# A change to a kernel

A Trainium2 kernel in Tile. Each change is traced through the code before it is run; then its result is given, and at the end why.

## The inputs

The reference program's inputs, by name, type and shape:

~~~text
x: float32 [4096, 512]
adj: int32 [4096, 4096]
L0_gnn_W: float32 [8, 512, 64]
L0_gnn_a: float32 [8, 128, 1]
L1_gnn_W1: float32 [8, 512, 64]
L1_gnn_a1: float32 [8, 128]
L1_gnn_Wo: float32 [512, 512]
L1_gnn_ao: float32 [1024]
L1_gnn_lin1_w: float32 [512, 1024]
L1_gnn_lin1_b: float32 [1024]
L1_gnn_lin2_w: float32 [1024, 512]
L1_gnn_lin2_b: float32 [512]
~~~

## The kernel

This version passes the check below. Parts that the changes do not touch are left out, as marked.

~~~python
import heapq
import math
from contextlib import ExitStack
import concourse.bass as bass
import concourse.tile as tile
from concourse import mybir
from concourse.bass import ts
from concourse.masks import make_identity
from concourse._compat import with_exitstack
F32 = mybir.dt.float32
BF16 = mybir.dt.bfloat16
I32 = mybir.dt.int32
# ... lines 13 to 17 left out
PSUM = bass.MemoryType.PSUM
DRAM = bass.MemoryType.DRAM
P = 128
N = 4096
F = 512
NT = N // P
NB = 512
NBLK = N // NB
NJ = NB // P
FC = F // P
# ... lines 28 to 31 left out
HF = F // 2
# ... lines 33 to 35 left out
HS = 8
# ... lines 37 to 62 left out
class Part:
    def __init__(self, t):
# ... lines 65 to 96 left out
        assert self.off > 0 and self.chunks[0] + self.chunks[1] >= self.n
    def units(self):
# ... lines 99 to 101 left out
        for _ in range(steps - 1):
            assert a + size <= self.off and b - size >= self.chunks[0]
            out.append(([(a, size), (b - size, size)], list(range(size)), list(range(size, 2 * size))))
            a, b = a + size, b - size
        assert b - a <= GC
# ... lines 107 to 120 left out
def dense_path(
# ... lines 122 to 132 left out
    lin1_w: bass.AP,
    lin1_b: bass.AP,
    lin2_w: bass.AP,
    lin2_b: bass.AP,
    out: bass.AP,
):
    nc = tc.nc
    st0 = Stage("l0", 8, 64, dest_first=False)
# ... lines 141 to 151 left out
    mask_t_d = dram.tile([NBLK, P, NT, NB], I8, name="mask_t_d")
    x1_d = dram.tile([N, F], F32, name="x1_d")
    for st in (st0, st1, st2):
        hs = st.heads
        st.h_d = dram.tile([N, hs * st.width], F32, name=f"h_{st.name}")
        st.d_row = dram.tile([hs * NT, P], F32, name=f"drow_{st.name}")
        st.u_row = dram.tile([hs * NT, P], F32, name=f"urow_{st.name}")
        st.v_row = dram.tile([hs * NT, P], F32, name=f"vrow_{st.name}")
        st.s = const.tile([P, hs, NT], F32, name=f"s_{st.name}")
        st.d = const.tile([P, hs, NT], F32, name=f"d_{st.name}")
        st.d2 = const.tile([P, hs, NT], F32, name=f"d2_{st.name}")
# ... lines 163 to 165 left out
    def load_projection(pool, st, w, a):
# ... lines 167 to 171 left out
        with tc.tile_pool(name=f"wload_{st.name}", bufs=2) as wp:
# ... lines 173 to 181 left out
    def project(sb, ps, st, proj, src, t):
# ... lines 183 to 188 left out
        nc.scalar.copy(xt, pt)
        ph = ps.tile([P, hs, dm], F32, name="ph")
        for c in range(FC):
            nc.tensor.matmul(ph, xt[:, c, :], w_sb[:, c], start=(c == 0), stop=(c == FC - 1))
# ... lines 193 to 198 left out
        nc.scalar.copy(h_sb[:, :, :dm], ph)
# ... lines 200 to 212 left out
    def row_shifts(st, first):
        hs = st.heads
        with tc.tile_pool(name=f"mx_{st.name}", bufs=1) as big, tc.tile_pool(
            name=f"mx2_{st.name}", bufs=2
        ) as sb, tc.tile_pool(name=f"mxp_{st.name}", bufs=2, space=PSUM) as ps:
# ... lines 218 to 277 left out
    def load_mask(pool, stage, b, first):
        tiles = []
        for g in range(NT // MG):
            mk = pool.tile([P, MG, NB], I8, name="mkt", bufs=6 if first else 5)
            if first:
                half = MG // 2
                for i in range(2):
                    lo = g * MG + i * half
                    raw = stage.tile([P, half, NB], I32, name="rawt")
                    nc.sync.dma_start(
                        raw,
                        adj_t[lo * P : (lo + half) * P, ts(b, NB)].rearrange(
# ... lines 290 to 300 left out
    def weights(sb, st, masks, h, b):
        ub = sb.tile([P, NB], F32, name="ub")
        nc.sync.dma_start(ub, row_of(st.u_row, h, b * NB, NB))
        vb = sb.tile([P, NB], F32, name="vb")
        nc.sync.dma_start(vb, row_of(st.v_row, h, b * NB, NB))
        for c in range(0, NT, G):
            lg = sb.tile([P, G, NB], F32, name="lg")
            for i in range(G):
                low = sb.tile([P, NB], F32, name="low")
# ... lines 310 to 315 left out
            pw = sb.tile([P, G, NB], F32, name="pw")
            nc.scalar.activation(pw, lg, AF.Exp)
            yield c, pw
    def elu(sb, t):
        ex = sb.tile([P, F], F32, name="ex")
# ... lines 321 to 336 left out
    def heads_attention(st, first, nxt, proj_of, finish):
        hs, dm, w = st.heads, st.dim, st.width
        with ExitStack() as pools:
            big = pools.enter_context(tc.tile_pool(name=f"big_{st.name}", bufs=1))
            proj = load_projection(big, nxt, *proj_of)
# ... lines 342 to 344 left out
            ps = pools.enter_context(tc.tile_pool(name=f"ps_{st.name}", bufs=1, space=PSUM))
            hsb = load_h(big, st)
            cs = column_sums(big, ps, st, hsb).rearrange("p (h w) -> p h w", h=hs)
            for b in range(NBLK):
                masks = load_mask(sb, sb, b, first)
                num = big.tile([P, NJ, hs, w], F32, name="num")
                for h in range(hs):
                    acc = pacc.tile([w, NB], F32, name="acc")
# ... lines 353 to 361 left out
                    ot = sb.tile([w, NB], F32, name="ot")
                    nc.scalar.copy(ot, acc)
# ... lines 364 to 366 left out
                    nc.scalar.copy(num[:, :, h, :], po[:, :, :w])
                o = big.tile([P, NJ, F], F32, name="o")
# ... lines 369 to 383 left out
                for j in range(NJ):
                    project(sb, ps, nxt, proj, o[:, j, :], b * NJ + j)
    def finish0(sb, o, b):
        for j in range(NJ):
            xr = sb.tile([P, F], F32, name="xr")
            nc.sync.dma_start(xr, x[ts(b * NJ + j, P), :])
            nc.gpsimd.tensor_add(o[:, j, :], o[:, j, :], xr)
        tiles = [o[:, j, :] for j in range(NJ)]
        layernorm(sb, tiles, tiles)
        for j in range(NJ):
            nc.sync.dma_start(x1_d[ts(b * NJ + j, P), :], tiles[j])
    def finish1(sb, o, b):
        for j in range(NJ):
            elu(sb, o[:, j, :])
    with tc.tile_pool(name="pre1", bufs=1) as big, tc.tile_pool(name="pre", bufs=3) as sb, \
            tc.tile_pool(name="prep", bufs=2, space=PSUM) as ps:
        proj = load_projection(big, st0, w0, a0)
        for t in range(NT):
            xr = sb.tile([P, F], F32, name="xr")
            nc.sync.dma_start(xr, x[ts(t, P), :])
            project(sb, ps, st0, proj, xr, t)
    row_shifts(st0, first=True)
    heads_attention(st0, True, st1, (w1, a1), finish0)
    row_shifts(st1, first=False)
    heads_attention(st1, False, st2, (wo, ao), finish1)
    st = st2
    row_shifts(st, first=False)
    with tc.tile_pool(name="big_l2", bufs=1) as big, tc.tile_pool(name="sb_l2", bufs=2) as sb, \
            tc.tile_pool(name="wk_l2", bufs=2) as wk, \
            tc.tile_pool(name="acc_l2", bufs=1, space=PSUM) as pacc, \
# ... lines 414 to 422 stand in the diff
        pb = ps.tile([P, HC], F32, name="pc")
        nc.tensor.transpose(pb, l1b_r, ident[:HC, :HC])
        nc.vector.tensor_copy(l1b, pb)
        l2b = big.tile([P, F], F32, name="l2b")
        nc.sync.dma_start(l2b, lin2_b.partition_broadcast(P))
        pcs = ps.tile([P, FC], F32, name="p1")
        for c in range(FC):
            for k in range(NT):
                nc.tensor.matmul(
                    pcs[:, c : c + 1], hsb[:, k, ts(c, P)], ones[:, :1],
                    start=(k == 0), stop=(k == NT - 1),
                )
        cs = big.tile([P, FC], F32, name="cs")
        nc.vector.tensor_copy(cs, pcs)
        for b in range(NBLK):
            masks = load_mask(sb, None, b, False)
            acc = [pacc.tile([P, NB], F32, name=f"acc{c}") for c in range(FC)]
            total = sb.tile([P, G, NB], F32, name="total")
            for k, pw in weights(wk, st, masks, 0, b):
                for i in range(G):
                    for c in range(FC):
# ... lines 444 to 451 left out
            den = pacc.tile([P, NB], F32, name="den")
            for i in range(G):
                nc.tensor.matmul(den, ones, total[:, i, :], start=(i == 0), stop=(i == G - 1))
            none = sb.tile([P, NB], F32, name="none")
            nc.vector.tensor_scalar(none, den, 0.5, None, op0=OP.is_lt)
            rd = sb.tile([P, NB], F32, name="rd")
            nc.vector.scalar_tensor_tensor(rd, none, float(N), den, op0=OP.mult, op1=OP.add)
            nc.vector.reciprocal(rd, rd)
            ht = big.tile([P, FC, NB], F32, tag="ht", name="ht")
# ... lines 461 to 467 left out
            hid = big.tile([P, HC, NB], F32, name="hid")
            for k in range(HC):
                p1 = ps.tile([P, NB], F32, name="p1")
                for c in range(FC):
                    nc.tensor.matmul(
                        p1, l1w[:, c, ts(k, P)], ht[:, c, :], start=(c == 0), stop=(c == FC - 1)
                    )
                nc.scalar.activation(hid[:, k, :], p1, AF.Relu, bias=l1b[:, k : k + 1])
            y = big.tile([P, NJ, F], F32, tag="ht", name="y")
            for j in range(NJ):
                xr = sb.tile([P, F], F32, name="xr")
                nc.sync.dma_start(xr, x1_d[ts(b * NJ + j, P), :])
                nc.gpsimd.tensor_add(xr, xr, l2b)
                p2 = ps.tile([P, F], F32, name="pc")
                for k in range(HC):
                    nc.tensor.matmul(
                        p2, hid[:, k, ts(j, P)], l2w[:, k, :], start=(k == 0), stop=(k == HC - 1)
# ... lines 485 to 491 left out
def sparse_path(
# ... lines 493 to 504 left out
    lin1_w: bass.AP,
    lin1_b: bass.AP,
    lin2_w: bass.AP,
    lin2_b: bass.AP,
    out: bass.AP,
):
    nc = tc.nc
    pts = parts()
    for n, p in enumerate(pts):
        p.first = sum(q.n for q in pts[:n])
        p.at = sum(q.blocks for q in pts[:n])
# ... lines 516 to 552 left out
    class Stage2:
        def __init__(self, name, heads, dim, dest_first):
            self.name, self.heads, self.dim, self.dest_first = name, heads, dim, dest_first
            self.row = F + heads if heads > 1 else F + 2
            self.part = HF + heads // 2
            self.wide = HF + heads
            self.table = dram.tile([N + 1, self.row], F32, name=f"table_{name}")
# ... lines 560 to 564 left out
    st0 = Stage2("t0", 8, 64, dest_first=False)
    st1 = Stage2("t1", 8, 64, dest_first=True)
    st2 = Stage2("t2", 1, 512, dest_first=True)
    x1_d = dram.tile([N, F], F32, name="sx1_d")
# ... lines 569 to 573 left out
    def load_projection(pool, sb, st, w, a):
        hs, dm = st.heads, st.dim
        st.w = pool.tile([P, FC, 2, st.wide], F32, name=f"sw_{st.name}")
# ... lines 577 to 597 left out
        def sums(side, c, prod):
            d = (side == 1) == st.dest_first
            if hs > 1:
                nc.vector.tensor_reduce(
                    by_head(st.w[:, c])[:, :, :, dm] if d else st.w[:, c, :, st.part :],
# ... lines 603 to 612 left out
    def turn_in(sb, ps, st, src, t):
        pt = ps.tile([P, FC, P], F32, name="pt", tag="ph")
# ... lines 615 to 622 left out
    def project_half(ps, st, columns, j, n=P):
        ph = ps.tile([P, st.wide], F32, name="ph")
        for c in range(FC):
            nc.tensor.matmul(ph[:n], columns(c), st.w[:, c, j], start=(c == 0), stop=(c == FC - 1))
        return ph
    def project_in(ps, st, columns, n=P):
        return [project_half(ps, st, columns, j, n) for j in range(2)]
    def part_out(st, hrow, ph, j, t, n=P):
        hs = st.heads
        part = HF + hs // 2 if hs > 1 else HF + j
        at = j * st.part if hs > 1 else 1 + j * HF
        nc.scalar.copy(hrow[:n, at : at + part], ph[:n, :part])
        if t < NT:
            m = hs // 2 if hs > 1 else 1 - j
            if m:
                nc.scalar.copy(st.s[:, t, j * m : (j + 1) * m], ph[:, st.wide - m :])
    def project_out(sb, st, halves, t, n=P):
        hs = st.heads
        hrow = sb.tile([P, F + HS], F32, name="hrow")[:n, : st.row]
        if hs == 1:
            nc.scalar.copy(hrow[:, 0:1], ones[:n])
        for j, ph in enumerate(halves):
            part = HF + hs // 2 if hs > 1 else HF + j
            at = j * st.part if hs > 1 else 1 + j * HF
            nc.scalar.copy(hrow[:, at : at + part], ph[:n, :part])
        nc.sync.dma_start(st.table[t * P : t * P + n, :], hrow)
        st.hrow = hrow
        if t < NT:
            for j, ph in enumerate(halves):
                m = hs // 2 if hs > 1 else 1 - j
                if m:
                    nc.scalar.copy(st.s[:, t, j * m : (j + 1) * m], ph[:, st.wide - m :])
    def split_s(sb, st, lo, n):
        shape = [P, n, 2, st.heads]
        s2 = sb.tile([P, 8, 2, HS], F32, name="s2")[:, :n, :, : st.heads]
        nc.vector.tensor_tensor(
            s2,
            st.s[:, lo : lo + n, None, :].to_broadcast(shape),
            half[:, None, :, None].to_broadcast(shape),
            op=OP.mult,
        )
        part = st.s3[:, lo : lo + n]
        nc.vector.tensor_copy(part[:, :, :, 0, :], s2)
        nc.vector.tensor_sub(s2, s2, part[:, :, :, 0, :])
        nc.vector.tensor_copy(part[:, :, :, 1, :], s2)
        nc.vector.tensor_sub(part[:, :, :, 2, :], s2, part[:, :, :, 1, :])
    def row_of_s(diag, ps, st):
        per = min(st.heads, 4)
        for lo in range(0, st.heads, per):
            for h in range(per):
                nc.scalar.activation(diag[:, lo + h], ident, AF.Copy, scale=st.s[:, 0, lo + h : lo + h + 1])
# ... lines 674 to 686 stand in the diff
            if lo < hi:
                nc.vector.tensor_reduce(rest[:, i], st.xparts[:, :, lo:hi], AX.X, OP.add)
            else:
                nc.vector.memset(rest[:, i], 0.0)
        nc.vector.tensor_add(rest[:, 0], rest[:, 0], rest[:, 1])
        nc.vector.tensor_scalar_mul(rest[:, 0], rest[:, 0], 1.0 / N)
        halves = project_in(ps, st, lambda c: rest[:, 0, c : c + 1], 1)
        mrow = pool.tile([1, F + HS], F32, name="mrow")[:, : st.row]
        if st.heads == 1:
            nc.scalar.copy(mrow[:, 0:1], ones[:1])
        for j, ph in enumerate(halves):
            part = HF + st.heads // 2 if st.heads > 1 else HF + j
            at = j * st.part if st.heads > 1 else 1 + j * HF
            nc.scalar.copy(mrow[:, at : at + part], ph[:1, :part])
        return mrow
    def finish_mean(ps, st, mrow):
        lo = 0 if st.heads > 1 else 1
        mid = st.row // 2
        for a, b in ((lo, mid), (mid, st.row)):
            pm = ps.tile([P, st.wide], F32, name="ph")
            nc.tensor.matmul(pm[:1, : b - a], share, st.hrow[:, a:b], start=True, stop=True)
            nc.vector.tensor_add(mrow[:, a:b], mrow[:, a:b], pm[:1, : b - a])
        nc.sync.dma_start(st.table[N : N + 1, :], mrow)
    def edge_constants(big):
# ... lines 711 to 736 left out
        before = big.tile([P, P], F32, name="before")
# ... lines 738 to 742 left out
        after = big.tile([P, P], F32, name="after")
# ... lines 744 to 749 left out
        for i, (key, value) in enumerate((
# ... lines 751 to 754 left out
        def by_parts(name, of, rows=slice(0, P), rest=None):
            out_ = big.tile([P, len(pts)], F32, name=name)
            if rest is not None:
# ... lines 758 to 770 left out
        rooms = {
            "n": by_parts("room_n", lambda p: 2 * p.chunks[0] * P),
            "all": by_parts("room", lambda p: p.n * P),
# ... lines 774 to 776 left out
    class Clock:
        def __init__(self):
            self.now, self.due, self.count, self.spare, self.idle = 0.0, [], 0, 0.0, []
        def later(self, delay, fn, *args):
            self.count += 1
            heapq.heappush(self.due, (self.now + delay, self.count, fn, args))
        def tick(self, cost):
            end = self.now + cost
            self.spare = min(self.spare + 1.5 * cost, 4.0)
            while True:
                if self.due and self.due[0][0] <= end:
                    at, _, fn, args = heapq.heappop(self.due)
                    self.now = max(self.now, at)
                    fn(*args)
                elif self.idle and self.spare > 0 and self.idle[0][0] <= end:
                    at, cost_, fn, args = self.idle.pop(0)
                    self.now = max(self.now, at)
# ... lines 794 to 797 left out
            self.now = end
    def find_edges(big, sb, ps, pk, constants, clock, between):
        frac, places, iota_e, iota_k, row1, own_b, before, values, mids, ends_at, rooms = constants
# ... lines 801 to 809 left out
        heavy = [v for v, p in enumerate(pts) if p.t < 8]
        light = [v for v, p in reversed(list(enumerate(pts))) if p.t >= 8]
# ... lines 812 to 815 left out
        assert sorted(turns_) == list(range(nv))
        tiles = []
# ... lines 818 to 840 left out
        def fill(i):
# ... lines 842 to 845 left out
            for j in [a] + list(range((a // KW + 1) * KW, b, KW)):
                e, w = min(b, (j // KW + 1) * KW), j // KW
                out_ = key[:, j - w0_ : e - w0_]
                ways = [(half_b, sgs[pts[v].t, 0]), (ident_b, sgs[pts[v].t, 1])]
                for i_, (of, sg) in enumerate(ways):
                    nc.tensor.matmul(out_, of, sg[:, j % HW : j % HW + e - j], start=(i_ == 0), stop=False)
                nc.tensor.matmul(out_, places[:, w], frac[:, j % KW : j % KW + e - j], start=False, stop=True)
            clock.spare -= 1.29 * (b - a) / 1024
        def front(v, lst):
# ... lines 855 to 885 left out
            clock.later(2.2, middle, v, qs, lim, off)
        def middle(v, qs, lim, off):
            if comparing:
                return clock.later(0.3, middle, v, qs, lim, off)
# ... lines 890 to 894 left out
            clock.spare -= 0.3
# ... lines 896 to 906 left out
            nc.scalar.copy(rhs[:, :, : k + 1], q2)
# ... lines 908 to 910 left out
            def compare():
                nc.vector.tensor_scalar(here, far, lim[:, 1:2], None, op0=OP.is_lt)
                comparing.remove(v)
                for lo in range(0, p.n, per):
                    clock.later(0.5 + 1e-3 * wide, queue, v, rhs, rest, lo, per)
                yield 0.07 + wide / 960
            clock.later(1.0 + 1e-3 * wide, side.insert, 0, compare())
        waiting, using, side, comparing = [], [], [], []
# ... lines 919 to 923 left out
        def back(v, rhs, rest, lo, per):
# ... lines 925 to 932 left out
            for block, groups, chunks in blocks_in(p, lo, m):
                for of, w in ((rhs, k + 2), (rest, k + 1)):
                    if last:
                        nc.tensor.matmul(*last, start=False, stop=False)
                    clock.spare -= 0.11
# ... lines 938 to 940 left out
            nc.scalar.copy(nl[:, cs], pl[:, :, k + 1])
            clock.later(1.6, pick, v, lo, per, pl)
        def settle(lo, hi):
            if lo == hi:
                return
            assert found.issuperset(range(lo, hi))
# ... lines 947 to 964 left out
        def picks(v, lo, per, pl):
# ... lines 966 to 980 left out
            if waiting:
                clock.later(0.4, back, *waiting.pop(0))
# ... lines 983 to 986 left out
        def step():
            one = side.pop(0)
            cost = next(one, None)
            if cost is not None:
                side.append(one)
                clock.tick(cost)
# ... lines 993 to 1034 left out
        for g, (v, _, a, _) in enumerate(windows):
# ... lines 1036 to 1061 left out
        for n, v in enumerate(turns_):
# ... lines 1063 to 1068 left out
            for cost in maxima(v, cand):
                clock.tick(cost)
# ... lines 1071 to 1074 left out
        while side or clock.due or clock.idle:
            if side:
                step()
            else:
                clock.spare = 1.0
                clock.tick(0.5)
        settle_all()
        assert settled[0] == settled[1]
# ... lines 1083 to 1091 left out
        nc.vector.tensor_tensor(full, pt[:1], rooms["all"][:1], op=OP.is_gt)
# ... lines 1093 to 1095 left out
    def doubt(sb, st):
        rd = st.rd.rearrange("p t h -> p (t h)")
        ok = sb.tile([P, F], F32, name="ex")[:, : NT * st.heads]
# ... lines 1099 to 1103 left out
    def blocks_in(p, lo, m):
        out = []
        for i in range(p.blocks):
            mine = [(g, c - lo) for g, c in enumerate((i, p.off + i)) if i < p.chunks[g] and lo <= c < lo + m]
            if len(mine) == 2:
                out.append((i, slice(0, 2), slice(mine[0][1], mine[1][1] + 1, p.off)))
            elif mine:
# ... lines 1111 to 1113 left out
    class Unit:
# ... lines 1115 to 1119 left out
        def cut(self, m):
            (first, n), = self.runs
            one = Unit(self.t, [(first, m)], [[k for k in slots if k < m] for slots in self.slots])
            two = Unit(self.t, [(first + m, n - m)], [[k - m for k in slots if k >= m] for slots in self.slots])
            one.first, two.last = self.first, self.last
            return [one, two]
# ... lines 1126 to 1134 left out
    def units_of(order):
        units = []
        for t in order:
            if t == 0:
                steps = math.ceil(NT / GC)
                cuts = [NT * i // steps for i in range(steps + 1)]
                units += [Whole(a, b) for a, b in zip(cuts, cuts[1:])]
                continue
            own = [
                Unit(t, [(p.first + i, n) for i, n in runs], slots)
                for p in pts if p.t == t for runs, *slots in p.units()
            ]
            own[0].first = own[-1].last = True
            units += own
        return units
# ... lines 1150 to 1152 left out
    class Attention:
        def __init__(self, st, gp, wk, pacc, ps, sb=None):
            self.st, self.gp, self.wk, self.pacc, self.ps, self.sb = st, gp, wk, pacc, ps, sb
            self.s, self.ls, self.acc, self.seen = {}, {}, {}, {}
        def gather(self, u):
            u.g = self.gp()
            if u.t == 0:
                nc.gpsimd.dma_start(
                    u.g[:, : u.n, : self.st.row],
# ... lines 1162 to 1164 left out
            for k, c in enumerate(u.chunks):
                nc.gpsimd.indirect_dma_start(
                    out=u.g[:, k, : self.st.row],
# ... lines 1168 to 1173 left out
        def spread(self, t):
# ... lines 1175 to 1200 left out
            for cut in cuts[:-1]:
                collect(*scores(*cut))
# ... lines 1203 to 1210 left out
        def spread_all(self, both, turns):
            st = self.st
            for i, some in enumerate(turns):
                lo, hi = some[0].first, some[-1].first + some[-1].n
                pss = self.ps.tile([P, F], F32, name="pss", tag=("px", "py")[i])[:, : 3 * (hi - lo)]
# ... lines 1216 to 1235 left out
        def scores(self, u):
# ... lines 1237 to 1241 left out
            d = by_head(u.g[:, : u.n])[:, :, :, DM] if hs > 1 else u.g[:, : u.n, F + 1 : self.st.row]
# ... lines 1243 to 1260 left out
        def weights_of_first(self, u):
            d = u.g[:, : u.n, F + 1]
# ... lines 1263 to 1270 left out
        def add_first(self, u):
            if u.first:
                self.acc[0] = self.pacc.tile([P, 2, F], F32, name="acc")
            for k in range(u.n):
                for j, (a, b) in enumerate(((0, HF + 1), (HF + 1, F + 1))):
# ... lines 1276 to 1282 left out
        def scale(self, u):
# ... lines 1284 to 1290 left out
            node = {k: nl[:, c : c + 1] for k, c in enumerate(u.chunks)}
            seen, left = self.seen[u.t]
            todo, at = [], 0
            for g, slots in enumerate(u.slots):
                of_g = iota_n[:, g * HN : (g + 1) * HN]
                if hs > 1 and slots:
                    k, n_ = slots[0], len(slots)
                    c = u.chunks[k]
                    assert u.chunks[k : k + n_] == list(range(c, c + n_))
# ... lines 1300 to 1306 left out
                for i, k in enumerate(slots):
# ... lines 1308 to 1320 left out
        def sum(self, u):
# ... lines 1322 to 1324 left out
            if u.first:
                self.acc[u.t] = self.pacc.tile([P, 2, F], F32, name="acc")
            acc, part = self.acc[u.t], self.st.part
            if hs > 1:
                halves = u.g[:, :n].rearrange("p n (j w) -> p (n j) w", j=2)
                ways = [(acc[:, j, :part], lambda k, j=j: halves[:, 2 * k + j]) for j in range(2)]
            else:
                ways = [
                    (acc[:, 0, : HF + 1], lambda k: u.g[:, k, : HF + 1]),
                    (acc[:, 1, 1 : HF + 1], lambda k: u.g[:, k, HF + 1 : F + 1]),
                ]
            for m in sorted({x[0] for x in todo}):
                for out_, rows in ways:
# ... lines 1338 to 1342 left out
        def inverse(self, sb, t):
            rd = self.st.rd[:, t]
            if self.st.heads > 1:
                nc.vector.reciprocal(
                    rd.rearrange("p (j h) -> p j h", j=2), by_head(self.acc[t][:, :, : self.st.part])[:, :, :, DM]
# ... lines 1348 to 1350 left out
        def normal(self, sb, t, o=None):
            if o is None:
                o = sb.tile([P, F], F32, name="o")
            acc, rd = self.acc.pop(t), self.st.rd[:, t]
            if self.st.heads > 1:
                shape = [P, 2, HS // 2, DM]
                nc.vector.tensor_tensor(
                    o.rearrange("p (j h w) -> p j h w", j=2, w=DM),
                    by_head(acc[:, :, : self.st.part])[:, :, :, :DM],
# ... lines 1360 to 1367 left out
    class First:
        def __init__(self, at, sb, pacc, turns):
            self.at, self.st, self.sb, self.pacc, self.turns = at, at.st, sb, pacc, turns
            self.total = sb.tile([P, 2, at.st.part], F32, name="total0", bufs=1)
# ... lines 1372 to 1374 left out
        def ask(self):
            while self.asked < min(self.summed + DW, NT):
                rows = self.rows[self.asked] = self.sb.tile([P, F + HS], F32, name="rows0", bufs=DW)
# ... lines 1378 to 1380 left out
        def make(self, step=0):
# ... lines 1382 to 1388 left out
            d8 = self.sb.tile([P, HS], F32, name="d8", bufs=2)
            w = self.w[b] = self.sb.tile([P, HS, P], F32, name="w0", bufs=DW)
            nc.scalar.activation(d8, d, AF.Copy, scale=0.8)
            nc.scalar.activation(d, d, AF.Exp, scale=0.2)
            for h in range(HS):
                nc.scalar.activation(w[:, h], self.st.s_row[:, h], AF.Exp, scale=0.8, bias=d8[:, h : h + 1])
            for h in range(HS):
                nc.scalar.activation(rows[:, h, :DM], rows[:, h, :DM], AF.Copy, scale=rows[:, h, DM : DM + 1])
        def sort_out(self):
# ... lines 1398 to 1402 left out
            nc.vector.scalar_tensor_tensor(
                w, w, 1.0, mask0[:, self.turns[b], None, :].to_broadcast([P, HS, P]), op0=OP.max, op1=OP.mult
            )
        def add(self, n):
            acc = self.acc = self.pacc.tile([P, 2, F], F32, name="acc")
            lo, hi = self.summed, min(self.summed + n, self.sorted)
            self.summed = hi
            for b in range(lo, hi):
                rows, w = self.rows.pop(b), self.w.pop(b)
                for j in range(2):
                    for k in range(HS // 2):
                        h = j * HS // 2 + k
                        nc.tensor.matmul(
                            acc[:, j, k * HD : (k + 1) * HD], w[:, h], rows[:, h * HD : (h + 1) * HD],
                            start=(b == lo and k == 0), stop=(b == hi - 1 and k == HS // 2 - 1),
# ... lines 1418 to 1420 left out
        def take(self):
            if self.acc is None:
                return
            part = self.acc[:, :, : self.st.part]
            if self.begun:
                nc.vector.tensor_copy(self.total, part)
            else:
                nc.vector.tensor_add(self.total, self.total, part)
# ... lines 1429 to 1431 left out
    def elu(sb, o):
        ex = sb.tile([P, F], F32, name="ex")
        nc.scalar.activation(ex, o, AF.Relu, scale=-1.0)
        nc.scalar.activation(ex, ex, AF.Exp, scale=-1.0)
        return lambda: nc.vector.scalar_tensor_tensor(o, ex, -1.0, o, op0=OP.add, op1=OP.max)
    def layernorm(sb, y):
        bs = sb.tile([P, 6], F32, name="bs")
        nc.vector.bn_stats(bs, y)
        mv = sb.tile([P, 2], F32, name="mv")
        nc.vector.bn_aggr(mv, bs)
        rs = sb.tile([P, 2], F32, name="rstd")
        lg, r = rs[:, 0:1], rs[:, 1:2]
        nc.scalar.activation(lg, mv[:, 1:2], AF.Ln, bias=eps)
        nc.scalar.activation(r, lg, AF.Exp, scale=-0.5)
        def rest():
            nc.vector.scalar_tensor_tensor(lg, mv[:, 1:2], EPS, r, op0=OP.add, op1=OP.mult)
            nc.vector.scalar_tensor_tensor(lg, lg, -0.5, r, op0=OP.mult, op1=OP.mult)
            nc.vector.scalar_tensor_tensor(r, lg, 1.5, r, op0=OP.add, op1=OP.mult)
            nc.vector.tensor_scalar(y, y, mv[:, 0:1], r, op0=OP.subtract, op1=OP.mult)
        return rest
    def heads_layer(gp, wk, sb, pp, st, nxt, fetch, finish, clear):
        many = [t for i in range(8) for t in (2 + i, NT // 2 - i)][: NT // 2 - 1]
        order = [t for pair in zip(range(NT - 1, NT // 2, -1), many) for t in pair] + [1]
# ... lines 1455 to 1460 stand in the diff
                tc.tile_pool(name=f"hq_{st.name}", bufs=2, space=PSUM, reuse_waits="tile") as ps, \
                tc.manual_schedule():
            at = Attention(st, gp, wk, pacc, one, whole)
# ... lines 1464 to 1471 stand in the diff
                at.gather(u)
            for t in order[:2]:
                extra[t] = fetch(t)
            for _ in range(DW):
                first.make()
                first.sort_out()
            first.add(DW)
            first.take()
            for t in order[:2]:
                at.spread(t)()
            at.weights(units[0])
            def divide_first():
                at.inverse(sb, 0)
                o = at.normal(sb, 0, spare())
                finish(o, 0, extra.pop(0))()
                return norm, 0, o, lambda: None
            def spare():
                return first.sb.tile([P, F + HS], F32, name="rows0", bufs=DW)[:, :F]
            def divide(t):
                at.inverse(sb, t)
                o = at.normal(sb, t)
                return norm, t, o, finish(o, t, extra.pop(t))
            def norm(t, o, rest):
                rest()
                xt = turn_in(pp, ps, nxt, o, t)
                return project, t, xt
            def project(t, xt):
                return rows, t, project_in(ps, nxt, lambda c: xt[:, c, :])
            def rows(t, halves):
                project_out(pp, nxt, halves, t)
                out_.add(t)
                if t == 0:
                    return row, 0
                lo, n = next((lo, n) for lo, n in groups if lo <= t < lo + n)
                return (split, lo, n) if out_.issuperset(range(lo, lo + n)) else None
            def row(t):
                row_of_s(first.sb.tile([P, HS, P], F32, name="w0", bufs=DW), ps, nxt)
            def split(lo, n):
                split_s(pp, nxt, lo, n)
            def run(of):
                mine = [way for way in ways if way[0] is of]
                for way in ([w for w in mine if w[1] != 0] or mine)[:1]:
                    ways.remove(way)
                    nxt_ = of(*way[1:])
                    if nxt_:
                        ways.append(nxt_)
            ways, out_, resting = [], set(), None
            for i, u in enumerate(units):
                pos = order.index(u.t)
                spread = None
# ... lines 1522 to 1527 stand in the diff
                if i > 0:
                    first.make(i)
                held = None
                at.scale(u)
                first.take()
                if taken:
                    first.add(DB)
                    held = divide(order[pos - 1]) if pos > 0 else None
                    if first.summed == NT:
                        extra[0] = fetch(0, spare())
                        resting = i + 2
# ... lines 1539 to 1553 stand in the diff
                elif u.first and pos > 0:
                    ways.append((divide, order[pos - 1]))
                    run(divide)
                if i == resting:
# ... lines 1558 to 1565 stand in the diff
                    if of is rows and len(out_) == NT:
                        finish_mean(ps, nxt, mrow)
    late = layers.enter_context(tc.tile_pool(name="late", bufs=1, side="right"))
    st0.s_row = st1.s_row = late.tile([P, HS, P], F32, name="s_row")
    with ExitStack() as pools:
        big = pools.enter_context(tc.tile_pool(name="eb", bufs=1))
        sb = pools.enter_context(tc.tile_pool(name="es", bufs=2))
        ps = pools.enter_context(tc.tile_pool(name="ep", bufs=1, space=PSUM))
        pp = pools.enter_context(tc.tile_pool(name="eq", bufs=2, space=PSUM))
        pk = pools.enter_context(tc.tile_pool(name="ek", bufs=2, space=PSUM))
        constants = edge_constants(big)
        clock = Clock()
        xsum = big.tile([P, F], F32, name="xsum")
        def weigh(steps, gap, lag):
            for i, make in enumerate(steps):
                clock.later(i * gap, lambda make=make: clock.later(lag, make()))
        xrs = {}
        def ask0(t):
            if t < NT:
                xrs[t] = sb.tile([P, F], F32, name="xr")
                nc.sync.dma_start(xrs[t], x[ts(t, P), :])
        def turn0(t):
            xr = xrs.pop(t)
            pt = pp.tile([P, FC, P], F32, name="pt", tag="ph")
            for c in range(FC):
                nc.tensor.transpose(pt[:, c, :], xr[:, ts(c, P)], ident)
            xt = sb.tile([P, FC, P], F32, name="xt")
# ... lines 1593 to 1602 stand in the diff
            if j == 0:
                clock.idle.append((clock.now + 0.5, 1.95, half0, (t, xt, 1)))
        def out0(t, ph, j):
            if j == 0:
                clock.hrow = sb.tile([P, F + HS], F32, name="hrow")
            part_out(st0, clock.hrow, ph, j, t)
            if j == 0:
                return
            nc.sync.dma_start(st0.table[ts(t, P), :], clock.hrow)
            if t % 8 == 7:
                clock.later(0.5, split_s, sb, st0, t - 7, 8)
# ... lines 1614 to 1620 stand in the diff
            raw = sb.tile([P, 8, P], I32, name="raw0", bufs=1)
            nc.sync.dma_start(raw, adj_t[c * 8 * P : (c + 1) * 8 * P, 0:P].rearrange("(c p) n -> p c n", p=P))
            clock.later(4.0, lambda: nc.vector.tensor_scalar(mask0[:, ts(c, 8)], raw, 0.5, None, op0=OP.is_gt))
        def between(n):
            if n in (6, 9, 12, 15):
                mask_of_0((n - 6) // 3)
            if n < 0:
                clock.later(5.0, weigh, load_projection(big, sb, st0, w0, a0), 1.4, 2.8)
                clock.later(12.0, ask0, 0)
                clock.later(12.0, ask0, 1)
                clock.idle.append((clock.now + 18.0, 0.95, turn0, (0,)))
            if n == 14:
                steps = load_projection(late, sb, st1, w1, a1)
                clock.later(20.0, weigh, steps, 4.0, 3.0)
            if n == 22:
                steps = load_projection(late, sb, st2, wo, ao)
                clock.later(20.0, weigh, steps, 4.0, 3.0)
        find_edges(big, sb, ps, pk, constants, clock, between)
    keep = ctx.enter_context(tc.tile_pool(name="lk", bufs=GT, reuse_waits="tile"))
    wk = ctx.enter_context(tc.tile_pool(name="lw", bufs=3, reuse_waits="tile"))
    sb = ctx.enter_context(tc.tile_pool(name="ls", bufs=2, reuse_waits="tile"))
    pp = layers.enter_context(tc.tile_pool(name="lp", bufs=2, side="right", reuse_waits="tile"))
    more = layers.enter_context(tc.tile_pool(name="lg", bufs=GB - GT, side="right", reuse_waits="tile"))
    whole = layers.enter_context(tc.tile_pool(name="lf", bufs=1, side="right", reuse_waits="tile"))
    turns = [0]
    def gp():
        turns[0] += 1
        return (keep if (turns[0] - 1) % GB < GT else more).tile([P, GC, F + HS], F32, name="g")
    def fetch0(t, xr=None):
        if xr is None:
            xr = sb.tile([P, F], F32, name="xr", bufs=3)
# ... lines 1652 to 1658 left out
            nc.sync.dma_start(x1_d[ts(t, P), :], o)
        return rest
    heads_layer(gp, wk, sb, pp, st0, st1, fetch0, finish0, True)
    heads_layer(gp, wk, sb, pp, st1, st2, lambda t, xr=None: None, lambda o, t, _: elu(sb, o), False)
    with tc.tile_pool(name="ta", bufs=2, space=PSUM, reuse_waits="tile") as pacc, \
            tc.tile_pool(name="tp", bufs=1, space=PSUM, reuse_waits="tile") as ps, tc.manual_schedule():
        few = NT - 12
        blocks = [[NT - 1, NT - 2], [NT - 3, NT - 4], [NT - 5, NT - 6, NT - 10, NT - 11]]
        blocks += [[1 + b, few // 2 - b, few // 2 + 1 + b, few - b] for b in range(few // NJ)]
        blocks.insert(4, [NT - 9, 0, NT - 8, NT - 7])
        assert sorted(sum(blocks, [])) == list(range(NT))
        order = [t for block in blocks for t in block]
        units = units_of(order)
        units[:1] = units[0].cut(2)
        at = Attention(st2, lambda: keep.tile([P, GC, F + HS], F32, name="g"), wk, pacc, ps)
        for u in units[:GT]:
            at.gather(u)
        middle = next(i for i, p in enumerate(pts) if 2 * p.first >= total)
        at.spread_all(scores2, [pts[middle:], pts[:middle]])
        layers.close()
        big = at.sb = ctx.enter_context(tc.tile_pool(name="tb", bufs=1, side="right", reuse_waits="tile"))
        l1b_r = big.tile([HC, P], F32, name="sl1b_r")
        nc.sync.dma_start(l1b_r, lin1_b.rearrange("(c p) -> c p", p=P))
        l1w = big.tile([P, FC, HID], F32, name="sl1w")
        nc.sync.dma_start(l1w, lin1_w.rearrange("(c p) o -> p c o", p=P))
        l2w = big.tile([P, HC, F], F32, name="sl2w")
        nc.sync.dma_start(l2w, lin2_w.rearrange("(c p) o -> p c o", p=P))
        l2b = big.tile([P, F], F32, name="sl2b")
        nc.sync.dma_start(l2b, lin2_b.partition_broadcast(P))
        hts, hids, rights, lefts, ready, open_, prepared = {}, {}, {}, {}, [], [], [None, None]
        def fold(t):
            o = at.normal(sb, t)
            elu(sb, o)()
            return o
        def turn(t, o):
            b = next(b for b, block in enumerate(blocks) if t in block)
            j, nb = blocks[b].index(t), len(blocks[b])
            if j == 0:
                while any(r[0] in firsts and r[1] == b - 2 for r in ready):
                    piece()
                hts[b] = big.tile([P, FC, NB], F32, name="sht", bufs=2)
            pt = ps.tile([P, FC, P], F32, name="pt")
            for c in range(FC):
                nc.tensor.transpose(pt[:, c, :], o[:, ts(c, P)], ident)
            nc.scalar.copy(hts[b][:, :, ts(j, P)], pt)
            if j == nb - 1:
                size = NB // (nb * HN)
                if nb > 2 and not prepared[0]:
                    prepared[0] = 1
                    ready.append((sums_of_l1w,))
                if nb == 2:
# ... lines 1710 to 1730 left out
        def bank(name):
            return ps.tile([P, NB], F32, name=name, tag=name)
# ... lines 1733 to 1747 left out
        def sums_of_l1w():
            rest, prepared[0] = left_sums(
                *(l1w[:, ts(i, 2), ts(j, NB)] for j in range(2) for i in range(2)), ("l1s1", "l1s2", "l1s4"), [P, 2, NB]
            )
            rest()
        def sums_of_l2w():
            prepared[1] = right_sums(
                *(l2w[:, ts(i, 4), ts(j, HF)] for i in range(2) for j in range(2)), ("l2t1", "l2t2", "l2t4"), [P, 4, HF]
# ... lines 1756 to 1760 left out
        def product1(out_, i, own, ks):
            a, b = prepared[0][i - 1], own["right"][i - 1]
            out_ = out_.rearrange("p (k n) -> p k n", k=len(ks))
            for m, k in enumerate(ks):
# ... lines 1765 to 1775 left out
        def relu(to, src, ks, lo):
            for m, k in enumerate(ks):
# ... lines 1778 to 1781 left out
        def plain(b, ks):
            if ks[0] == 0:
                hids[b] = big.tile([P, HC, NB], F32, name="shid")
            for i, k in enumerate(ks):
                n = len(blocks[b]) * P
                p1 = bank(("px", "py")[i])[:, :n]
                for c in range(FC):
                    nc.tensor.matmul(
                        p1, l1w[:, c, ts(k, P)], hts[b][:, c, :n], start=(c == 0), stop=(c == FC - 1)
# ... lines 1791 to 1794 left out
        def first1(b, ks, own):
            if ks[0] == 0:
                hids[b] = big.tile([P, HC, NB], F32, name="shid")
                shape = [P, 2, NB // 2]
# ... lines 1799 to 1804 left out
            def rest():
                own["u1"] = big.tile([P, NB], F32, name="u1")
                nc.scalar.copy(own["u1"], x_)
# ... lines 1808 to 1813 left out
        def first2(b, ks, own):
# ... lines 1815 to 1817 left out
            def rest():
                own["u2"], own["u4"] = big.tile([P, NB], F32, name="u2"), big.tile([P, NB], F32, name="u4")
# ... lines 1820 to 1844 left out
        def load(b, r, own, i):
            own[i] = xr = big.tile([P, F], F32, name="xr2") if i else sb.tile([P, F], F32, name="xr", bufs=3)
            nc.sync.dma_start(xr, x1_d[ts(blocks[b][i * len(blocks[b]) // 2 + r], P), :])
        def second1(b, r, own):
# ... lines 1849 to 1853 left out
            def rest():
                if r == 0:
                    rest_()
                own["u1"] = big.tile([P, NB], F32, name="u1")[:, :HF]
                nc.scalar.copy(own["u1"], x_[:, :HF])
# ... lines 1859 to 1862 left out
        def second2(b, r, own):
# ... lines 1864 to 1867 left out
            def rest():
                own["u2"], own["u4"] = (big.tile([P, NB], F32, name=n)[:, :HF] for n in ("u2", "u4"))
# ... lines 1870 to 1893 left out
                store(b, len(blocks[b]) // 2 + r, own[1])
            open_.append(rest)
        firsts = plain, first1, first2, first3, first4
        at.weights(units[0])
        l1b = big.tile([P, HC], F32, name="sl1b")
        def size_of(u):
            return u.n if u.t else 2 * u.n
        pace = {t: 0.0 for t in blocks[0]}
        for last, block in zip(blocks, blocks[1:]):
            chunks = sum(size_of(u) for u in units if u.t in block)
            pace.update((t, 4 * len(last) / chunks) for t in block)
        due, folded = 0.0, None
        for i, u in enumerate(units):
            if i == 2:
                pb = ps.tile([P, HC], F32, name="pt")
                nc.tensor.transpose(pb, l1b_r, ident[:HC, :HC])
                nc.vector.tensor_copy(l1b, pb)
            pos = order.index(u.t)
            if folded:
                turn(*folded)
                folded = None
            if i in (8, 12):
# ... lines 1916 to 1921 stand in the diff
            if i + GT < len(units):
                at.gather(units[i + GT])
            close()
            if u.first and pos > 0:
                folded = order[pos - 1], fold(order[pos - 1])
            due = min(due + size_of(u) * pace[u.t], 5.0)
            while due >= 1 and ready:
                due -= 1
                piece()
        if folded:
            turn(*folded)
        at.inverse(sb, order[-1])
        turn(order[-1], fold(order[-1]))
        doubt(sb, st2)
        piece()
        nc.vector.tensor_scalar(worst[:, 0:1], worst[:, 0:1], 1.0, None, op0=OP.is_ge)
        pf = ps.tile([P, FC, P], F32, name="pt")
        nc.tensor.matmul(pf[:1, 0, 0:1], worst[:, 0:1], ones, start=True, stop=True)
        nc.vector.tensor_copy(flag, pf[:1, 0, 0:1])
        while ready:
            piece()
# ... lines 1943 to 1959 left out
def kernel(**inputs):
# ... lines 1961 to 1964 left out
    host = {
# ... lines 1966 to 1974 left out
        "lin1_w": given["L1_gnn_lin1_w"],
        "lin1_b": given["L1_gnn_lin1_b"],
        "lin2_w": given["L1_gnn_lin2_w"],
# ... lines 1978 to 1987 left out
    args.append(nc.dram_tensor("out_0_dram", (N, F), F32, kind="ExternalOutput").ap())
# ... lines 1989 to 1992 left out
~~~

## The check

Each version is built for the chip and then run in the instruction-level simulator with its race detector on. The run must end, and the outputs must be finite and agree with the reference within bounds. A version can fail by a data race, a semaphore race, a deadlock, NaN or inf, wrong values, a read of memory that it has not written, or a refusal by the build. The simulator fills memory that was never written with NaN and refuses most reads of bytes that still belong to an earlier tile. Tile gives a tile its slot at its first write; tiles of one tag take their slots in the order in which the code first writes them, while other ready work may be reordered; a deadlock over slots is found when the kernel is built.

## Change 1, to the kernel above

~~~diff
--- before.py
+++ after.py
@@ -414,9 +414,7 @@
             tc.tile_pool(name="ps_l2", bufs=1, space=PSUM) as ps:
         hsb = load_h(big, st)
         l1w = big.tile([P, FC, HID], F32, name="l1w")
-        nc.sync.dma_start(l1w, lin1_w.rearrange("(c p) o -> p c o", p=P))
         l2w = big.tile([P, HC, F], F32, name="l2w")
-        nc.sync.dma_start(l2w, lin2_w.rearrange("(c p) o -> p c o", p=P))
         l1b_r = big.tile([HC, P], F32, name="l1b_r")
         nc.sync.dma_start(l1b_r, lin1_b.rearrange("(c p) -> c p", p=P))
         l1b = big.tile([P, HC], F32, name="l1b")
@@ -674,13 +672,14 @@
             pr = ps.tile([P, 4, P], F32, name="pr", tag="ph")[:, :per]
             nc.tensor.matmul(pr, ones_w, diag[:, lo : lo + per], start=True, stop=True)
             nc.scalar.copy(st.s_row[:, lo : lo + per], pr)
-    def project_mean(sb, ps, st, xsum):
+    def project_mean(sb, ps, st, xsum, mrow):
         pm = ps.tile([P, FC], F32, name="pm", tag="ph")
         for c in range(FC):
             nc.tensor.matmul(pm[:, c : c + 1], xsum[:, ts(c, P)], share, start=True, stop=True)
         mean = sb.tile([P, FC], F32, name="mean")
         nc.scalar.copy(mean, pm)
-        project_out(sb, st, project_in(ps, st, lambda c: mean[:, c : c + 1], 1), NT, 1)
+        for j, ph in enumerate(project_in(ps, st, lambda c: mean[:, c : c + 1], 1)):
+            nc.scalar.copy(mrow[:, j * st.part : (j + 1) * st.part], ph[:1, : st.part])
     def mean_of_all_but(pool, ps, st, t):
         rest = pool.tile([P, 2, FC], F32, name="rest_mean")
         for i, (lo, hi) in enumerate(((0, t), (t + 1, NT))):
@@ -1455,6 +1454,7 @@
         assert sorted(order) == list(range(1, NT))
         units = units_of(order)
         units[-1:] = units[-1].cut(units[-1].n - 2)
+        units[:1] = units[0].cut(2)
         groups = [(1, 1), (2, 6), (8, 8), (16, 8), (24, 8)]
         with tc.tile_pool(name=f"ha_{st.name}", bufs=2, space=PSUM, reuse_waits="tile") as pacc, \
                 tc.tile_pool(name=f"hp_{st.name}", bufs=1, space=PSUM, reuse_waits="tile") as one, \
@@ -1464,8 +1464,7 @@
             extra = {}
             if clear:
                 for _ in range(GB):
-                    g = gp().rearrange("p k f -> p (k f)")
-                    nc.vector.memset(g, 0.0)
+                    nc.vector.memset(gp().rearrange("p k f -> p (k f)").bitcast(BF16), 0.0)
             first = First(at, whole, pacc, order[:-1] + [0, 1])
             first.ask()
             for u in units[:GB]:
@@ -1522,6 +1521,7 @@
                 if u.first and pos + 2 < NT - 1:
                     spread = at.spread(order[pos + 2])
                     extra[order[pos + 2]] = fetch(order[pos + 2])
+                run(project)
                 if i + 1 < len(units):
                     at.weights(units[i + 1])
                 taken = u.first and first.sorted - first.summed >= min(DB, NT - first.summed) > 0
@@ -1539,15 +1539,11 @@
                 at.sum(u)
                 if i + GB < len(units):
                     at.gather(units[i + GB])
-                run(project)
+                run(row)
+                late_split = [way for way in ways if way[0] is split]
                 run(rows)
                 if first.sorted < first.made - 1 or first.made == NT:
                     first.sort_out()
-                run(split)
-                run(row)
-                if i == len(units) - 2:
-                    assert all(way[0] is split for way in ways)
-                    mrow = mean_of_all_but(pp, ps, nxt, u.t)
                 run(norm)
                 if held:
                     ways.append(held)
@@ -1558,8 +1554,13 @@
                     ways.append(divide_first())
                 if spread:
                     spread()
+                if late_split:
+                    run(split)
             assert resting and resting < len(units) - 4
+            assert all(way[0] is split for way in ways)
             ways.append((divide, order[-1]))
+            run(divide)
+            mrow = mean_of_all_but(pp, ps, nxt, order[-1])
             while ways:
                 for of in (project, rows, row, split, norm, divide):
                     run(of)
@@ -1593,10 +1594,15 @@
             nc.scalar.copy(xt, pt)
             if t == 0:
                 nc.gpsimd.tensor_copy(xsum, xr)
-            else:
+            elif t < NT - 1:
                 nc.gpsimd.tensor_add(xsum, xsum, xr)
+            if t == NT - 2:
+                clock.idle.append((clock.now + 2.0, 2.3, mean_of_most, ()))
             ask0(t + 2)
             clock.idle.append((clock.now + 2.0, 1.95, half0, (t, xt, 0)))
+        def mean_of_most():
+            clock.mrow = sb.tile([1, F + HS], F32, name="mrow", bufs=1)[:, : st0.row]
+            project_mean(sb, pp, st0, xsum, clock.mrow)
         def half0(t, xt, j):
             ph = project_half(pp, st0, lambda c: xt[:, c, :], j)
             clock.later(1.5, out0, t, ph, j)
@@ -1614,7 +1620,8 @@
             if t == 0:
                 clock.later(1.0, row_of_s, sb.tile([P, HS, P], F32, name="diag", bufs=1), pp, st0)
             if t == NT - 1:
-                clock.later(2.0, project_mean, sb, pp, st0, xsum)
+                st0.hrow = clock.hrow
+                clock.later(0.5, lambda: finish_mean(pp, st0, clock.mrow))
             else:
                 clock.idle.append((clock.now, 0.95, turn0, (t + 1,)))
         def mask_of_0(c):
@@ -1916,6 +1923,10 @@
                 doubt(sb, st0 if i == 8 else st1)
             if i + 1 < len(units):
                 at.weights(units[i + 1])
+            if i < 2:
+                nc.scalar.dma_start(l1w[:, ts(i, 2)], lin1_w[ts(i, F // 2), :].rearrange("(c p) o -> p c o", p=P))
+            elif i < 4:
+                nc.scalar.dma_start(l2w[:, ts(i - 2, 4)], lin2_w[ts(i - 2, NB), :].rearrange("(c p) o -> p c o", p=P))
             if u.first and pos > 0:
                 at.inverse(sb, order[pos - 1])
             at.add(u)
~~~

### Trace

1. The hunks, in order.
- a. `dense_path`: the `dma_start` calls into `l1w` and `l2w` (pool `big_l2`) are removed; both `tile()` calls stay.
- b. `project_mean` takes `mrow` and copies two PSUM halves into it in place of `project_out`.
- c. `heads_layer`: `units[0]` is cut at 2.
- d. The clearing memset runs on a `BF16` view of the `g` tiles.
- e. `run(project)` moves ahead of `at.weights`; `run(row)` moves ahead of `run(rows)`; `split` runs last, under `late_split`.
- f. `mean_of_all_but` moves after the loop, behind `run(divide)`.
- g. `xsum` leaves out tile 31; `mean_of_most` is queued at `t == 30`, with a new tile `mrow`, `bufs=1`.
- h. `out0` at tile 31 sets `st0.hrow` and calls `finish_mean`.
- i. Last sparse loop: four ScalarE-queue DMAs into `l1w` and `l2w`, trips 0 to 3.

2. Hunk a: who writes the dense `l1w` and `l2w` now? The names are locals of `dense_path`, made by `big.tile([P, FC, HID], F32, name="l1w")` and `big.tile([P, HC, F], F32, name="l2w")`. The printed code from there to the block loop writes `l1b_r`, `pb`, `l1b`, `l2b`, `pcs` and `cs` only. The DMAs of hunk i sit at lines 1927 and 1929, in `sparse_path`, where `l1w` is the tile `name="sl1w"` of pool `tb`. That is another tile in another function. Lines 444 to 451 and 461 to 467 are left out; they lie inside the block loop, and the removed lines were the loads of these weights in the passing version.

3. The readers stay. For `b = 0, k = 0, c = 0`, `nc.tensor.matmul(p1, l1w[:, c, ts(k, P)], ht[:, c, :], ...)` takes `l1w[:, 0, 0:128]` as its stationary operand. For `j = 0, k = 0` the second matmul takes `l2w[:, 0, :]`. The same holds for `b = 4` and `b = 7`. No printed line writes either tile before these reads or after them. Tile gives a tile its slot at its first write, so these two tiles have readers and no write from which a slot could come. The waits Tile drew from the removed DMAs to these matmuls go with them.

4. Is this met when the kernel is built or only when it runs? Lines 1943 to 1959, which call the two paths, are left out. The printed code has `worst` turned into `flag` at the end of `sparse_path` (`nc.vector.tensor_copy(flag, pf[:1, 0, 0:1])`), after `doubt` on each stage, which marks the dense path as a fallback chosen on the device. A branch on a device value needs both sides traced and scheduled at build time. On that reading the dense matmuls need not execute for the check's input, yet they must be scheduled, and their operand has no slot. If the builder accepts such operands and the dense path executes, the read of unwritten bytes is met at run time, later than the build.

5. Hunk i: are the new loads well formed? `l1w` is `[P, 4, HID]`; `ts(i, 2)` gives chunks 0:2 and 2:4; `lin1_w[ts(i, 256), :]` gives rows 0:256 and 256:512, which rearrange to 2 chunks each. `sums_of_l2w` uses `ts(i, 4)` for `i` in 0, 1, so `HC = 8`; `lin2_w[ts(i - 2, 512), :]` gives 4 chunks each. Shapes agree, dtypes are both `F32`, and a plain copy from the ScalarE queue is legal. The earlier `nc.sync.dma_start(l1w, ...)` and `nc.sync.dma_start(l2w, ...)` on `sl1w` and `sl2w` are still there, so each byte is written twice with the same values. The Trainium skill, DMA: Bandwidth & Descriptors, warns that two DMAs are ordered only through the first one's completion semaphore; Tile tracks write-after-write on a tile and emits that wait. Cost only.

6. Hunks b, g, h: does the mean row still add up? `st0.part = 256 + 4 = 260`, `st0.row = 520`, `st0.wide = 264`. The copies fill `mrow[:, 0:260]` and `mrow[:, 260:520]` from `ph[:1, :260]`, the whole row. `xsum` holds tiles 0 to 30, its last add issued in `turn0(30)` before `mean_of_most` is queued. `finish_mean` with `lo = 0`, `mid = 260` adds `share` against `st.hrow[:, 0:260]` and `[:, 260:520]`, width 260 within 264. The definition of `share` is left out; it already serves both functions as the per-row weight. The projection is linear, so 31 tiles plus tile 31 give the full mean.

7. Is `clock.mrow` set before it is read? The idle list is popped from the front: `mean_of_most`, then `half0(30, 0)`, and `turn0(31)` is queued only from `out0(30, ·, 1)`. `finish_mean` follows `out0(31, ·, 1)`, where both halves of `clock.hrow` are written. PSUM tag `ph` in `pp` has 2 slots: `pm` is released by the copy to `mean`, and the two halves then take both slots. A `ph` from an earlier `half0` whose `out0` is still 1.5 ahead could hold a slot. `half0(29, ·, 1)` has had its `out0` before `turn0(30)`, and `pt` of tile 30 is copied at once, so none is pending.

8. Hunk d. A float32 row of `GC * 520` elements becomes twice as many bf16 elements in SBUF; zero bits are zero in both types, and every byte is covered.

9. Hunk c. `Unit.cut` unpacks `(first, n), = self.runs`, so it needs one run with `n > 2`. The first tile is `order[0] = 31`, the same tile whose first unit the last layer already cuts with `units[0].cut(2)`. `units_of` builds it identically in both places, so the unpacking holds.

10. Hunks e and f. Within one trip the order is now project, row, rows, norm, divide, split. A tile divided on trip i is normed on i+1, projected on i+2 and written out on i+3. The two `ph` halves therefore stay open across `run(row)` of the next trip and `run(norm)` of their own, and both take tag `ph` with 2 slots. `turn_in` in `norm` asks for `pt` with `tag="ph"`. On trip i+2, project fills both slots and `run(rows)` follows in the same trip, since `rows` was appended before it; so the write-out is on i+2, correcting the count above, and `norm` finds free slots. `run(row)` sits between project and rows: if row 0 is pending on a trip that also projects another tile, `pr` needs a third slot while both halves await later ScalarE copies. That would be a slot deadlock; it depends on unit counts in left-out lines and is possible only. The new `assert all(way[0] is split ...)` depends on the same counts. `mean_of_all_but` with `t = 1` reads `xparts` columns 0:1 and 2:32, all normed if that assert holds.

11. Weighing. The certain fault is in steps 2 and 3: dense `l1w` and `l2w` are read and never written, on every schedule. With slots given at the first write, it is expected to surface while the dense branch is built, before any simulation. The slot deadlock and the assert of step 10 are possible only. A run-time read of unwritten memory ranks second, and a pass needs the builder to accept operands without slots in a branch that is not taken. The forecast is a refusal by the build.

Verdict before the run: the build refuses it (chance of passing: 22 in 100).

### Result

The version deadlocked.

~~~text
DeadlockException: Deadlock detected!
Tile rows0_9529 (needed by I-9530, InstDMACopy from kernel.py::1377) is waiting for a slot of tag 'rows0' (without tag= or offset=, a tile's tag is its name) of pool 'lf' (bufs=4); all of that tag's slots are held by rows0_9336, rows0_9338, rows0_9340, rows0_9342.
Tile pr_9107 (needed by I-9108, InstMatmult from kernel.py::673) is waiting for a slot of tag 'ph' of pool 'hq_t0' (bufs=2); all of that tag's slots are held by ph_9066, ph_9071.
If the tiles on a line above must be live at the same time, raise bufs= for their tag or give some of them another tag.
  line 2000, in kernel: with tile.TileContext(nc) as tc:
~~~

## Trying a fix

Step 10 found it: pr_9107 (line 673, `row`) lacks a ph slot, held by ph_9066 and ph_9071 until `rows`. rows0_9529 likely waits downstream. `run(row)` must follow `run(rows)`. Step 2's slip is mended too: the loads removed belong in the sparse path, not the dense.

~~~diff
--- before.py
+++ after.py
@@ -415,5 +415,7 @@
         hsb = load_h(big, st)
         l1w = big.tile([P, FC, HID], F32, name="l1w")
+        nc.sync.dma_start(l1w, lin1_w.rearrange("(c p) o -> p c o", p=P))
         l2w = big.tile([P, HC, F], F32, name="l2w")
+        nc.sync.dma_start(l2w, lin2_w.rearrange("(c p) o -> p c o", p=P))
         l1b_r = big.tile([HC, P], F32, name="l1b_r")
         nc.sync.dma_start(l1b_r, lin1_b.rearrange("(c p) -> c p", p=P))
@@ -1540,7 +1542,7 @@
                 if i + GB < len(units):
                     at.gather(units[i + GB])
-                run(row)
                 late_split = [way for way in ways if way[0] is split]
                 run(rows)
+                run(row)
                 if first.sorted < first.made - 1 or first.made == NT:
                     first.sort_out()
@@ -1688,7 +1690,5 @@
         nc.sync.dma_start(l1b_r, lin1_b.rearrange("(c p) -> c p", p=P))
         l1w = big.tile([P, FC, HID], F32, name="sl1w")
-        nc.sync.dma_start(l1w, lin1_w.rearrange("(c p) o -> p c o", p=P))
         l2w = big.tile([P, HC, F], F32, name="sl2w")
-        nc.sync.dma_start(l2w, lin2_w.rearrange("(c p) o -> p c o", p=P))
         l2b = big.tile([P, F], F32, name="sl2b")
         nc.sync.dma_start(l2b, lin2_b.partition_broadcast(P))
~~~

Once `rows` has issued the copies out of both halves, `pr` can take their slots, and its own copies free them before `norm` asks for `pt`. The dense weights are written again. In the sparse path the four part loads cover both weights by trip 3; tile 30 is turned on trip 4 at the earliest, so their readers come later. Left-out readers and a second fault behind the deadlock are the remaining risks; a pass is likelier than not. Chance of passing: 82 in 100.

The patched version passed the check.

The pass confirms the order cure: `pr` is allocated only after both halves' copies are issued (for the check; no chip run). It gives up hunk e's place for `run(row)`. Another place, not run, is ahead of `run(project)`, where no half of an earlier trip is open; the try's "must follow `run(rows)`" is therefore stricter than the rule. The try's "Step 2's slip" is hunk a's slip, which step 2 found. That the removed loads were meant for the sparse path is a guess from hunk i. The weight hunks were not tested alone: the pass does not prove that the dense loads were missed by the build or that the duplicate sparse loads did harm.

## Why change 1 failed

The rule comes from the code and the message: live tiles of one tag cannot outnumber `bufs`, and a tile whose releasing copy comes later in one engine's fixed order than that engine's work on the new tile cannot free its slot in time. Before the change `run(project)` was followed directly by `run(rows)`, with `run(row)` behind it, so no half was open when `row_of_s` asked for its tile. After the change `row_of_s` asks between them: the matmul into `pr_9107` waits for a slot of `ph_9066` or `ph_9071`, and the ScalarE copies that would free those slots come behind the copy that reads `pr`. The four holders of `rows0` have higher numbers than `pr_9107`, so they were made later in the code; that their wait only follows from this one is inferred, and it too is gone in the patched version.

On a chip. The build stops while the instructions are being ordered, so no program exists and nothing reaches a chip.

The trace in hindsight. Step 10 reached the cause: "`pr` needs a third slot while both halves await later ScalarE copies". It then set it aside as "possible only" without asking how often `run(project)` finds work. The printed `run` prefers ways with `w[1] != 0`, and `assert resting and resting < len(units) - 4` has tile 0's chain begin inside the loop while other tiles are still divided, so the overlap could occur; the unit counts that decide it are left out, and the message shows that it did. Step 10's earlier sentence that the halves stay open across `run(row)` of the next trip and `run(norm)` of their own was false: they stay open across `run(row)` of their own trip, and `run(rows)` issues their copies before `run(norm)`.

Step 11 forecast "a refusal by the build" from step 3's "no write from which a slot could come". That assumed behaviour of the builder which no printed line states, while the check names slot deadlock as a build-time finding. Step 11 also ranked the slot deadlock as possible only, and the result refutes that ranking. The message names no dense tile. The missing writes of the dense `l1w` and `l2w` are a real second fault in the code, and the patched version restores both loads; how that fault fails alone was not run. The counts in steps 5 and 6 hold.

To carry over. When a change reorders calls that take tiles of one tag, list per trip which tiles of that tag are open at each new allocation, compare with `bufs`, and, where no slot is free, check whether the last uses that would free one wait for work on the new tile, by queue order on one engine or through other engines. A cycle found this way outranks a failure that rests on unstated builder behaviour.
